# Tail of the attention phase rebalanced: last row group's statistics, expert-weight scaling and split, bias fold, scatter order and pad writes

A Trainium2 kernel in raw Bass, reviewed for correctness before it was run.

## The reference

~~~python
import numpy as np
import jax
import jax.numpy as jnp
def _softmax(x, axis=-1):
    return jax.nn.softmax(x, axis=axis)
def _gelu(x):
    return jax.nn.gelu(x, approximate=True)
def _silu(x):
    return jax.nn.silu(x)
def _sigmoid(x):
    return jax.nn.sigmoid(x)
def _layernorm(x, axis=-1, eps=1e-05):
    m = jnp.mean(x, axis=axis, keepdims=True)
    v = jnp.var(x, axis=axis, keepdims=True)
    return (x - m) / jnp.sqrt(v + eps)
def _scatter_add(tgt, idx, src, axis=0):
    return tgt.at[idx].add(src)
def _segment_sum(src, seg, n):
    return jax.ops.segment_sum(src, seg, n)
kernel_name = 'mk_adj_ffn_d1_adj_r2_eef210'
def setup_inputs(seed: int=0):
    np.random.seed(seed)
    _w = jnp.asarray
    def _rec_inputs():
        import jax
        import jax.numpy as jnp
        _gk = jax.random.key(seed)
        x = -0.0005207 + 1.001 * jax.random.normal(jax.random.fold_in(_gk, 1), (4096, 128), jnp.float32)
        _a = jax.random.bernoulli(jax.random.fold_in(_gk, 2), 0.000976562, (4096, 4096))
        _a = jnp.logical_or(_a, jnp.swapaxes(_a, -1, -2))
        _a = jnp.logical_or(_a, jnp.eye(4096, dtype=bool))
        _af = _a.astype(jnp.float32)
        adj = _af
        return (x, adj)
    x, adj = _rec_inputs()
    def _L0_gnn_setup():
        import jax, jax.numpy as jnp
        import numpy as np
        N = 4096
        IN_DIM = 256
        HID = 128
        REL_DIM = 128
        key = jax.random.key(seed)
        ks = jax.random.split(key, 8)
        s = 1.0 / np.sqrt(IN_DIM)
        return {'relation': jax.random.normal(ks[0], (N, REL_DIM), dtype=jnp.float32), 'context': jax.random.normal(ks[1], (N, IN_DIM), dtype=jnp.float32), 'adj_tensor': jax.random.randint(ks[2], (N, N), 0, 2).astype(jnp.float32), 'W_common': jax.random.normal(ks[3], (HID, IN_DIM), dtype=jnp.float32) * s, 'w_left': jax.random.normal(ks[4], (HID,), dtype=jnp.float32) * (1.0 / np.sqrt(HID)), 'b_left': jax.random.normal(ks[5], (), dtype=jnp.float32) * 0.01, 'w_right': jax.random.normal(ks[6], (HID,), dtype=jnp.float32) * (1.0 / np.sqrt(HID)), 'b_right': jax.random.normal(ks[7], (), dtype=jnp.float32) * 0.01}
    _L0_gnn_all = _L0_gnn_setup()
    _L0_gnn_in = {k: v for k, v in _L0_gnn_all.items() if k in ('context', 'W_common', 'w_left', 'b_left', 'w_right', 'b_right')}
    del _L0_gnn_all
    def _L0_ffn_setup():
        import jax, jax.numpy as jnp
        import numpy as np
        TOP_K = 2
        LN_EPS = 1e-05
        key = jax.random.key(seed)
        ks = jax.random.split(key, 8)
        B, S, D, E, H = (16, 512, 128, 8, 512)
        x = jax.random.normal(ks[0], (B, S, D), dtype=jnp.float32)
        Wr = jax.random.normal(ks[1], (D, E), dtype=jnp.float32) * 0.1
        br = jnp.zeros((E,), dtype=jnp.float32)
        ln_g = jnp.ones((E, D), dtype=jnp.float32)
        ln_b = jnp.zeros((E, D), dtype=jnp.float32)
        W1 = jax.random.normal(ks[2], (E, D, H), dtype=jnp.float32) * (1.0 / np.sqrt(D))
        b1 = jnp.zeros((E, H), dtype=jnp.float32)
        W2 = jax.random.normal(ks[3], (E, H, D), dtype=jnp.float32) * (1.0 / np.sqrt(H))
        b2 = jnp.zeros((E, D), dtype=jnp.float32)
        return {'x': x, 'Wr': Wr, 'br': br, 'ln_g': ln_g, 'ln_b': ln_b, 'W1': W1, 'b1': b1, 'W2': W2, 'b2': b2}
    _L0_ffn_all = _L0_ffn_setup()
    _L0_ffn_in = {k: v for k, v in _L0_ffn_all.items() if k in ('Wr', 'br', 'ln_g', 'ln_b', 'W1', 'b1', 'W2', 'b2')}
    del _L0_ffn_all
    return {'x': x, 'adj': adj, 'L0_gnn_context': _L0_gnn_in['context'], 'L0_gnn_W_common': _L0_gnn_in['W_common'], 'L0_gnn_w_left': _L0_gnn_in['w_left'], 'L0_gnn_b_left': _L0_gnn_in['b_left'], 'L0_gnn_w_right': _L0_gnn_in['w_right'], 'L0_gnn_b_right': _L0_gnn_in['b_right'], 'L0_ffn_Wr': _L0_ffn_in['Wr'], 'L0_ffn_br': _L0_ffn_in['br'], 'L0_ffn_ln_g': _L0_ffn_in['ln_g'], 'L0_ffn_ln_b': _L0_ffn_in['ln_b'], 'L0_ffn_W1': _L0_ffn_in['W1'], 'L0_ffn_b1': _L0_ffn_in['b1'], 'L0_ffn_W2': _L0_ffn_in['W2'], 'L0_ffn_b2': _L0_ffn_in['b2']}
def reference(x, adj, L0_gnn_context, L0_gnn_W_common, L0_gnn_w_left, L0_gnn_b_left, L0_gnn_w_right, L0_gnn_b_right, L0_ffn_Wr, L0_ffn_br, L0_ffn_ln_g, L0_ffn_ln_b, L0_ffn_W1, L0_ffn_b1, L0_ffn_W2, L0_ffn_b2):
    import jax
    import jax.numpy as jnp
    def _L0_gnn_ref(relation, context, adj_tensor, W_common, w_left, b_left, w_right, b_right):
        import jax, jax.numpy as jnp
        import numpy as np
        N = 4096
        IN_DIM = 256
        HID = 128
        REL_DIM = 128
        in_fts = context @ W_common.T
        left = in_fts @ w_left + b_left
        right = in_fts @ w_right + b_right
        logits = left[:, None] + right[None, :]
        logits = jnp.where(logits >= 0, logits, 0.2 * logits)
        logits = jnp.where(adj_tensor <= 0.0, -jnp.inf, logits)
        coefs = jax.nn.softmax(logits, axis=-1)
        x = coefs @ relation
        return jax.nn.relu(x)
    def _L0_ffn_ref(x, Wr, br, ln_g, ln_b, W1, b1, W2, b2):
        import jax, jax.numpy as jnp
        import numpy as np
        TOP_K = 2
        LN_EPS = 1e-05
        B, S, D = x.shape
        N = B * S
        xt = x.reshape(N, D)
        logits = xt @ Wr + br
        probs = jax.nn.softmax(logits, axis=-1)
        top_p, top_idx = jax.lax.top_k(probs, TOP_K)
        weights = top_p / top_p.sum(axis=-1, keepdims=True)
        mu = xt.mean(axis=-1, keepdims=True)
        var = ((xt - mu) ** 2).mean(axis=-1, keepdims=True)
        xn = (xt - mu) * jax.lax.rsqrt(var + LN_EPS)
        xe = xn[None, :, :] * ln_g[:, None, :] + ln_b[:, None, :]
        h = jax.nn.gelu(jnp.einsum('end,edh->enh', xe, W1) + b1[:, None, :], approximate=False)
        y = jnp.einsum('enh,ehd->end', h, W2) + b2[:, None, :]
        y_tok = jnp.transpose(y, (1, 0, 2))
        sel = jnp.take_along_axis(y_tok, top_idx[:, :, None], axis=1)
        out = (weights[:, :, None] * sel).sum(axis=1)
        return out.reshape(B, S, D)
    x = x + _L0_gnn_ref(_layernorm(x, axis=-1), L0_gnn_context, adj, L0_gnn_W_common, L0_gnn_w_left, L0_gnn_b_left, L0_gnn_w_right, L0_gnn_b_right)
    x = x + _L0_ffn_ref(_layernorm(x, axis=-1)[None], L0_ffn_Wr, L0_ffn_br, L0_ffn_ln_g, L0_ffn_ln_b, L0_ffn_W1, L0_ffn_b1, L0_ffn_W2, L0_ffn_b2)[0]
    return x
_drawn_inputs = setup_inputs
def setup_inputs(seed=0):
    import zlib
    import numpy as np
    out = dict(_drawn_inputs(seed))
    spreads = {'L0_ffn_br': (0.0, 0.1),
     'L0_ffn_ln_g': (1.0, 0.2),
     'L0_ffn_ln_b': (0.0, 0.1),
     'L0_ffn_b1': (0.0, 0.1),
     'L0_ffn_b2': (0.0, 0.1)}
    factors = {}
    for name, (base, spread) in spreads.items():
        noise = np.random.default_rng([zlib.crc32(name.encode()), seed]).standard_normal(out[name].shape)
        drawn = base * np.exp(spread * noise) if base else spread * noise
        out[name] = jnp.asarray(drawn.astype(out[name].dtype))
    for name, factor in factors.items():
        out[name] = (out[name] * factor).astype(out[name].dtype)
    return out
~~~

## The kernel before

This version passed the check below.

Parts that the change does not touch are left out, as marked.

~~~python
import concourse.bass as bass
from concourse import mybir
from contextlib import ExitStack
FP32 = mybir.dt.float32
FP32R = mybir.dt.float32r
U32 = mybir.dt.uint32
ALU = mybir.AluOpType
BF16 = mybir.dt.bfloat16
I32 = mybir.dt.int32
ACT = mybir.ActivationFunctionType
AX_X = mybir.AxisListType.X
P = 128
N = 4096
D = 128
T = N // P
KC = 256 // P
IT = 4
G = T // IT
GI = IT * P
JC = 512
C = N // JC
JB = JC // P
RING = 4
NB = N // P
E = 8
H = 512
HB = H // P
DA = D + 1
SLOPE = 0.2
EPS = 1e-5
CT = 4
PAIRS = 6
XT = 8
DEEP = 4
AHEAD = 3
POST_OWN = 26
ACT_OWN = 2
POOL_OWN = 19
PW = D + 2
TR = 2 * P
REGION = N + TR
NT = 40
PADS = E * REGION
SPARE = NT - 2 * N // TR
# ... lines 45 to 62 left out
def build(nc, x, adj, context, W_common, w_left, b_left, w_right, b_right,
          Wr, br, ln_g, ln_b, W1, b1, W2, b2, out):
    ctx = ExitStack()
    with ctx:
        def sb(name, shape, dt=FP32):
            return ctx.enter_context(nc.sbuf_tensor(name, shape, dt))
        def sem(name):
            return ctx.enter_context(nc.semaphore(name))
        routed_rows = nc.dram_tensor("routed_rows", (PADS + SPARE * TR, PW), FP32, kind="Internal").ap()
        results = nc.dram_tensor("results", (2 * N + (E + SPARE) * TR, D), FP32, kind="Internal").ap()
# ... lines 73 to 156 left out
        ps = ctx.enter_context(nc.psum_tensor("psum", [P, 8, 512], FP32))
        SUMS, TURN, Y_T, BETA = 0, 2, 6, 7
# ... lines 159 to 170 left out
        tested, turned, t_ready, masked, p_free = (sem(n) for n in ("adj_tested", "adj_turned", "t_ready", "masked", "p_free"))
        sums_free, first_sums = sem("sums_free"), sem("first_sums_done")
        y_ready, yT_ps, yT_sb, lg_ps, lg_in, lg_exp = (sem(n) for n in ("y_ready", "yT_ps", "yT_sb", "lg_ps", "lg_in", "lg_exp"))
        rden_ok, relu_ok, x_new, stats_ok, norm_ok = (sem(n) for n in ("rden_ok", "relu_ok", "x_new", "stats_ok", "norm_ok"))
        xn_ready, pay_ready, either_ok, rank_ps, slot_ok, scattered = (sem(n) for n in ("xn_ready", "pay_ready", "either_ok", "rank_ps", "slot_ok", "scattered"))
        lnb_ps, bias_ready, table_ok, pads_out = sem("lnb_ps"), sem("bias_ready"), sem("table_ok"), sem("pads_out")
        xs_ld = [sem(f"rows_loaded{k}") for k in range(4)]
        x_turned, xT_sb = sem("x_turned"), sem("xT_sb")
        w1_here, w1_high, w1_split, x_low = sem("w1_here"), sem("w1_high"), sem("w1_split"), sem("x_low")
        w1_there = sem("w1_there")
        h_ps, h_gelu, spares_set, spares_out = sem("h_ps"), sem("h_gelu"), sem("spares_set"), sem("spares_out")
        y_ps, y_bias, y_gated, row_info = sem("y_ps"), sem("y_bias"), sem("y_gated"), sem("row_info")
        sent = [sem(f"result_sent{k}") for k in range(4)]
        res_ld, summed, stored = [sem(f"results_loaded{k}") for k in range(4)], sem("summed"), sem("stored")
        adj_v = adj.rearrange("(g i p) (c j) -> g c p i j", p=P, i=IT, j=JC)
        out_v = out.rearrange("(t p) d -> p t d", p=P)
        context_v = context.rearrange("(t p) k -> p t k", p=P)
        x_v = x.rearrange("(t p) d -> p t d", p=P)
        def steps(engine, body, own=None, per_step=0):
            for q in range(4):
                body(0, q)
# ... lines 192 to 204 left out
        def _(sp):
            def load(g, c):
                sp.dma_start(ring[:, c % RING], adj_v[g, c]).then_inc(adj_ld[c % RING], 16)
            sp.dma_start(wlr[:, 0:1], w_left.rearrange("(h o) -> h o", o=1)).then_inc(ld_small, 16)
            sp.dma_start(wlr[:, 1:2], w_right.rearrange("(h o) -> h o", o=1)).then_inc(ld_small, 16)
            sp.dma_start(wc_sb[:], W_common).then_inc(ld_small, 16)
            for col, b in ((0, b_left), (1, b_right)):
                sp.dma_start(blr[:, col:col + 1], b.rearrange("(a o) -> a o", a=1).broadcast_to([P, 1])).then_inc(ld_small, 16)
            def context_in(k):
                at = slice(CT * k, CT * (k + 1))
                sp.dma_start(ctx_sb[:, at], context_v[:, at]).then_inc(ld_ctx[k], 16)
            def x_in(k):
                at = slice(XT * k, XT * (k + 1))
                sp.dma_start(xt[:, at], x_v[:, at]).then_inc(ld_x[k], 16)
            for k in (0, 3, 1, 4):
                context_in(k)
# ... lines 221 to 229 left out
            load(0, 3)
            sp.wait_ge(spares_set, 1)
            sp.dma_start(routed_rows[PADS:PADS + SPARE * TR].rearrange("(j p) w -> p j w", p=P), padt[:]).then_inc(spares_out, 16)
            def loads(g, last):
                for c in range(C - RING if last else C):
                    sp.wait_ge(tested, g * C + (c + 1))
                    load(g + (1 if c >= C - RING else 0), (c + RING) % C)
            loads(0, False)
            sp.wait_ge(ctxT_ps, PAIRS)
            sp.wait_ge(dots, 1)
            sp.dma_start(w1.rearrange("p (e h) -> p e h", e=E), W1.rearrange("e d h -> d e h")).then_inc(ld_w, 16)
            sp.dma_start(w2.rearrange("p (e k d) -> p e k d", e=E, k=HB), W2.rearrange("e (k p) d -> p e k d", p=P)).then_inc(ld_w, 16)
            with sp.Fori(1, G - 1) as g:
                loads(g, False)
            loads(G - 1, True)
            sp.wait_ge(table_ok, 1)
            for e in range(E):
                at = sp.value_load(pad_at[0:1, e:e + 1], min_val=e * REGION, max_val=e * REGION + N)
                sp.dma_start(routed_rows[bass.ds(at, TR)].rearrange("(a p) w -> p a w", p=P), padt[:, 2 * e:2 * e + 2]).then_inc(pads_out, 16)
            sp.wait_ge(pads_out, 16 * E)
            sp.wait_ge(scattered, 16 * 2 * T)
            def rows_in(h, q):
                if not (isinstance(h, int) and h == 0):
                    sp.wait_ge(row_info, 4 * h + (q - 3))
                at = sp.value_load(table[0:1, 1, bass.ds(4 * h + q, 1)], min_val=0, max_val=PADS + (SPARE - 1) * TR)
                sp.dma_start(xs[:, q], routed_rows[bass.ds(at, TR)].rearrange("(a p) w -> p a w", p=P)).then_inc(xs_ld[q], 16)
            steps(sp, rows_in)
            for q in range(4):
                sp.wait_ge(sent[q], 32 * (NT // 4))
            for k in range(4):
                for o in range(2):
                    sp.dma_start(res[:, o, 8 * k:8 * k + 8],
                                 results[o * N + k * 8 * P:o * N + (k + 1) * 8 * P].rearrange("(t p) d -> p t d", p=P)).then_inc(res_ld[k], 16)
            for k in range(4):
                sp.wait_ge(summed, k + 1)
                sp.dma_start(out_v[:, 8 * k:8 * k + 8], res[:, 0, 8 * k:8 * k + 8]).then_inc(stored, 16)
            sp.wait_ge(stored, 16 * 4)
        @block.gpsimd
        def _(pool):
# ... lines 269 to 277 left out
            for dst, src, op in ((ident, ones, ALU.is_equal), (identb, onesb, ALU.is_equal)):
                nc.gpsimd.affine_select(out=dst[:], in_=src[:], compare_op=op, fill=0.0, base=0,
                                        pattern=[[-1, P]], channel_multiplier=1).then_inc(consts, 1)
            nc.gpsimd.memset(half[:], -0.5).then_inc(consts, 1)
            nc.gpsimd.affine_select(out=before[:], in_=onesb[:], compare_op=ALU.is_gt, fill=0.0, base=0,
                                    pattern=[[1, P]], channel_multiplier=-1).then_inc(consts, 1)
            nc.gpsimd.memset(xh[:, :, D:DA], 1.0).then_inc(consts, 1)
            for t, pattern, base, mult in ((iota8[:], [[1, E]], 0, 0), (region0[:], [[REGION, E]], 0, 0), (carry[:], [[REGION, E]], 0, 0),
                                           (kk[:], [[1, NT]], 0, 0)):
                nc.gpsimd.iota(t, pattern=pattern, base=base, channel_multiplier=mult,
                               allow_small_or_imprecise_dtypes=True).then_inc(consts, 1)
            nc.gpsimd.iota(dest[:], pattern=[[P, T], [N, 2]], base=0, channel_multiplier=1,
                           allow_small_or_imprecise_dtypes=True).then_inc(consts, 1)
            nc.gpsimd.iota(padt[:, :, D], pattern=[[P, 2 * E]], base=2 * N + TR * E, channel_multiplier=1,
                           allow_small_or_imprecise_dtypes=True).then_inc(spares_set, 1)
            def x_rstd(k):
                pool.wait_ge(var_ready, k + 1)
                at = slice(XT * k, XT * (k + 1))
                nc.gpsimd.tensor_tensor(ms[:, 5, at], ms[:, 4, at], half[:, at], ALU.pow).then_inc(rstd_ready, 1)
            pool.wait_ge(consts, 3)
            x_rstd(0)
            pool.wait_ge(rowmax, 1)
            nc.gpsimd.partition_all_reduce(rmax[:, 1:2], rmax[:, 0:1], P, bass.bass_isa.ReduceOp.max).then_inc(allmax, 1)
            def diagonal(g):
                nc.gpsimd.tensor_tensor(diag[:], ident[:].unsqueeze(1).broadcast_to([P, IT, P]),
                                        beta[:, bass.ds(IT * g, IT)].unsqueeze(2).broadcast_to([P, IT, P]), ALU.mult).then_inc(diag_ready, 1)
            pool.wait_ge(beta_ok, 1)
            diagonal(0)
            pool.dma_start(wr_sb[:], Wr).then_inc(ld_bias, 16)
            with nc.allow_non_contiguous_dma(reason="1024 elements each"):
                pool.dma_start(gcol[:], ln_g.rearrange("e d -> d e")).then_inc(ld_bias, 16)
                pool.dma_start(bcol[:], ln_b.rearrange("e d -> d e")).then_inc(ld_bias, 16)
            pool.dma_start(br_row[:], br.rearrange("(a e) -> a e", a=1).broadcast_to([P, E])).then_inc(ld_bias, 16)
            pool.dma_start(b2_row[:], b2.rearrange("(a e) d -> a (e d)", a=1).broadcast_to([P, E * D])).then_inc(ld_bias, 16)
            with nc.allow_non_contiguous_dma(reason="4096 elements"):
                pool.dma_start(b1c[:].rearrange("p (e j) -> p e j", e=E), b1.rearrange("e (j p) -> p e j", p=P)).then_inc(ld_bias, 16)
            for k in range(1, T // XT):
                x_rstd(k)
            def carry_wait(done):
                pool.wait_ge(pool_held, done + 1)
                nc.gpsimd.tensor_tensor(held[:, 0:1], held[:, 0:1], held[:, 0:1], ALU.mult).then_inc(pool_held, 1)
            nc.gpsimd.memset(held[:, 0:1], 0.0).then_inc(pool_held, 1)
            def next_diagonal(g):
                pool.wait_ge(brow_ps, g + 1)
                diagonal(g + 1)
            def moments(g, k):
                v = [post_stats[:, k, :, n] for n in range(6)]
                m = [pm[:, k, n] for n in range(8)]
                pool.wait_ge(stats_ok, 2 * g + (k + 1))
                own.mark(nc.gpsimd.tensor_tensor(m[0], v[1], v[4], ALU.add))
                own(nc.gpsimd.tensor_tensor(m[1], v[1], v[4], ALU.subtract))
                own.mark(nc.gpsimd.tensor_tensor(m[2], v[2], v[5], ALU.add))
                own(nc.gpsimd.tensor_tensor(m[3], m[1], m[1], ALU.mult))
                own.mark(nc.gpsimd.tensor_tensor(m[5], m[0], half[:, 0:IT], ALU.mult))
                own(nc.gpsimd.tensor_tensor(m[4], m[3], quarter_d[:], ALU.mult))
                own(nc.gpsimd.tensor_tensor(m[3], m[4], m[2], ALU.add))
                own(nc.gpsimd.tensor_tensor(m[4], m[3], inverse_d[:], ALU.mult))
                own(nc.gpsimd.tensor_tensor(m[3], m[4], eps[:], ALU.add))
                nc.gpsimd.tensor_tensor(m[6], m[3], half[:, 0:IT], ALU.pow).then_inc(norm_ok, 1)
                pool.wait_ge(norm_ok, 4 * g + (2 * k + 1))
                nc.gpsimd.tensor_tensor(m[7], m[5], m[6], ALU.mult).then_inc(norm_ok, 1)
            def post(g, rows_before=True, diagonal_too=True):
                pool.wait_ge(relu_ok, g + 1)
                nc.gpsimd.tensor_tensor(xt[:, bass.ds(IT * g, IT)], xt[:, bass.ds(IT * g, IT)], y1[:], ALU.add).then_inc(x_new, 1)
                moments(g, 0)
                if diagonal_too:
                    next_diagonal(g + 1)
                if rows_before:
                    pool.wait_ge(scattered, 16 * 2 * IT * g)
                moments(g, 1)
                own(nc.gpsimd.tensor_copy(pay[:, :, :, D], dest[:, bass.ds(IT * g, IT)]))
                pool.wait_ge(xn_ready, g + 1)
                pool.wait_ge(slot_ok, g + 1)
                carry_wait(g)
                for i in range(IT):
                    for k in range(2):
                        pool.indirect_dma_start(out=routed_rows, out_offset=bass.IndirectOffsetOnAxis(ap=slot[:, i, k:k + 1], axis=0),
                                                in_=pay[:, i, k], in_offset=None).then_inc(scattered, 16)
            next_diagonal(0)
            pool.wait_ge(spares_out, 16)
            nc.gpsimd.iota(padt[:, :, D], pattern=[[P, 2 * E]], base=2 * N, channel_multiplier=1,
                           allow_small_or_imprecise_dtypes=True).then_inc(consts, 1)
            post(0, rows_before=False)
            with pool.Fori(1, G - 2) as g:
                own.enter(g - 1, POOL_OWN)
                post(g)
                own.leave(G - 3)
            post(G - 2, diagonal_too=False)
            post(G - 1, diagonal_too=False)
            def send(h, q):
                pool.wait_ge(y_gated, 4 * h + (q + 1))
                carry_wait(4 * h + (q + G))
                for a in range(2):
                    pool.indirect_dma_start(out=results, out_offset=bass.IndirectOffsetOnAxis(ap=dq[:, q, a:a + 1], axis=0),
                                            in_=yo[:, q, a], in_offset=None).then_inc(sent[q], 16)
            steps(pool, send)
        @block.scalar
        def _(act):
            own = Count(act, act_own)
            act.wait_ge(folded, 2)
            nc.scalar.activation(wrows[:].rearrange("p o k -> p (o k)"), ps[:, 4], ACT.Copy).then_inc(rows_sb, 1)
            for n in range(PAIRS):
                act.wait_ge(ctxT_ps, n + 1)
                if n >= 2:
                    act.wait_ge(ctxT_used, n - 1)
                nc.scalar.activation(ctxT[:, n % 2], ps[:, 5 + n % 2], ACT.Copy).then_inc(ctxT_sb, 1)
            act.wait_ge(allmax, 2)
            nc.scalar.activation(uv[:, 0], lr[:, 1], ACT.Exp, bias=rmax[:, 2:3]).then_inc(u_ready, 1)
            nc.scalar.activation(uv[:, 1], lr[:, 1], ACT.Exp, bias=rmax[:, 3:4], scale=SLOPE).then_inc(u_ready, 1)
            act.wait_ge(beta_in, 1)
            nc.scalar.activation(beta[:], lR[:], ACT.Exp, scale=SLOPE - 1.0).then_inc(beta_ok, 1)
            act.wait_ge(u_ready, 3)
            def save_sums(g):
                for k, (s, n) in enumerate(((first_sums, g + 1), (p_free, g * NB + (NB + DEEP)))):
                    act.wait_ge(s, n)
                    nc.scalar.activation(gsum[:, 2 * k:2 * k + 2].rearrange("p b d -> p (b d)"),
                                         ps[:, SUMS + k, 0:2 * DA], ACT.Copy).then_inc(sums_free, 1)
            def post_relu(g):
                act.wait_ge(rden_ok, g + 1)
                for i in range(IT):
                    last = nc.scalar.activation(y1[:, i], gsum[:, i, 0:D], ACT.Relu, scale=rden[:, i:i + 1])
                last.then_inc(relu_ok, 1)
            def post_norm(g):
                act.wait_ge(norm_ok, 4 * g + 2)
                for i in range(IT):
                    last = nc.scalar.activation(y1[:, i], xt[:, bass.ds(IT * g + i, 1)].rearrange("p a d -> p (a d)"), ACT.Identity,
                                                scale=pm[:, 0, 6, i:i + 1], bias=pm[:, 0, 7, i:i + 1])
                last.then_inc(y_ready, 1)
            def post_T(g):
                act.wait_ge(yT_ps, g + 1)
                nc.scalar.activation(yT[:], ps[:, Y_T], ACT.Copy).then_inc(yT_sb, 1)
            def post_tokens(g):
                act.wait_ge(norm_ok, 4 * g + 4)
                for i in range(IT):
                    last = nc.scalar.activation(pay[:, i, 0, 0:D], y1[:, i], ACT.Identity,
                                                scale=pm[:, 1, 6, i:i + 1], bias=pm[:, 1, 7, i:i + 1])
                own(last)
                nc.scalar.activation(pay[:, :, 1, 0:D], pay[:, :, 0, 0:D], ACT.Copy).then_inc(xn_ready, 1)
            def post_exp(g):
                act.wait_ge(lg_in, g + 1)
                nc.scalar.activation(lg[:], lgs[:], ACT.Exp).then_inc(lg_exp, 1)
            services = {2: save_sums, 7: post_relu, 17: post_norm, 21: post_T, 25: post_tokens, 27: post_exp}
            def group(g, before_it):
                act.wait_ge(brow_ps, g + 1)
                if before_it:
                    act.wait_ge(t_ready, g * NB)
                own(nc.scalar.activation(beta_row[:], ps[:, BETA], ACT.Copy))
                for b in range(NB):
                    if before_it and b in services:
                        services[b](g - 1)
                    act.wait_ge(masked, g * NB + (b + 1))
                    nc.scalar.activation(tbuf[:, b % DEEP], beta_row[:], ACT.Relu, bias=uv[:, 2, b:b + 1],
                                         scale=uv[:, 1, b:b + 1]).then_inc(t_ready, 1)
            group(0, False)
            with act.Fori(1, G - 1) as g:
                own.enter(g - 1, ACT_OWN)
                group(g, True)
                own.leave(G - 2)
            group(G - 1, True)
            save_sums(G - 1)
            post_relu(G - 1)
            post_norm(G - 1)
            post_T(G - 1)
            post_tokens(G - 1)
            for e in range(E):
                act.wait_ge(w1_here, e + 1)
                nc.scalar.activation(w1_hi[:, e * H:(e + 1) * H].bitcast(FP32R), w1[:, e * H:(e + 1) * H], ACT.Copy).then_inc(w1_high, 1)
            post_exp(G - 1)
            def turn_out(h, q):
                if not (isinstance(h, int) and 4 * h + q < 2):
                    act.wait_ge(h_ps, 4 * h + (q - 1))
                act.wait_ge(x_turned, 4 * h + (q + 1))
                nc.scalar.activation(xT_hi[:, q % 2], ps[:, psX + q % 2, 0:TR], ACT.Copy).then_inc(xT_sb, 1)
            def gelu(h, q):
                e = act.value_load(table[0:1, 0, bass.ds(4 * h + q, 1)], min_val=0, max_val=E - 1)
                if not (isinstance(h, int) and 4 * h + q < 2):
                    act.wait_ge(y_ps, 4 * h + (q - 1))
                act.wait_ge(h_ps, 4 * h + (q + 1))
                for j in range(HB):
                    last = nc.scalar.activation(hT[:, q % 2, j], ps[:, psH + 2 * (q % 2) + j // 2, (j % 2) * TR:(j % 2 + 1) * TR],
                                                ACT.Gelu, bias=b1c[:, bass.ds(e * HB + j, 1)])
                last.then_inc(h_gelu, 1)
            act.wait_ge(bias_ready, 1)
            act.wait_ge(table_ok, 1)
            turn_out(0, 0)
            turn_out(0, 1)
# ... lines 464 to 469 left out
        def _(dve):
            own = Count(dve, dve_own)
            def centre(a, n):
# ... lines 473 to 479 left out
                own(nc.vector.scalar_tensor_tensor(m[0], m[5], D / 4.0, m[2], ALU.mult, ALU.add))
                nc.vector.tensor_scalar(m[4], m[0], 1.0 / D, EPS, ALU.mult, ALU.add).then_inc(var_ready, 1)
            dve.wait_ge(folded, 1)
            nc.vector.tensor_copy(wck[:].rearrange("p k o -> p (k o)"), ps[:, 1, 0:2 * KC]).then_inc(folded_sb, 1)
            def stats_of(k):
                dve.wait_ge(ld_x[k], 16)
                for t in range(XT * k, XT * (k + 1)):
                    own.mark(nc.vector.bn_stats(stats[:, t], xt[:, t]))
                own.wait()
                centre(XT * k, XT)
            def normal(k):
# ... lines 491 to 518 left out
            dve.wait_ge(u_ready, 1)
            nc.vector.tensor_scalar(uv[:, 2], uv[:, 0], -1.0, None, ALU.mult).then_inc(u_ready, 1)
            def test(g, c, k):
                if k == 0:
                    dve.wait_ge(adj_ld[c % RING], 16 * (g * (C // RING) + (c // RING + 1)))
                    dve.wait_ge(turned, g * NB + (c + 1) * JB)
                at = slice(k * IT // 2, (k + 1) * IT // 2)
                ins = nc.vector.tensor_scalar(mring[:, c % RING, at], ring[:, c % RING, at], 0.0, None, ALU.is_gt)
                if k == 1:
                    ins.then_inc(tested, 1)
            test(0, 0, 0)
            test(0, 0, 1)
# ... lines 531 to 533 left out
            def post_sums(g):
                dve.wait_ge(sums_free, 2 * g + 4)
                nc.vector.reciprocal(rden[:], gsum[:, :, D]).then_inc(rden_ok, 1)
            def post_stats_of(g, k, i):
                if i == 0:
                    dve.wait_ge(y_ready if k else x_new, g + 1)
                    nc.vector.memset(hold[:], 0.0)
                for n in (i, i + 1):
                    ins = nc.vector.bn_stats(post_stats[:, k, n], y1[:, n] if k else xt[:, IT * g + n])
                    own.mark(ins)
                if i == 2:
                    own.wait()
                    nc.vector.memset(hold[:], 0.0).then_inc(stats_ok, 1)
            def post_logits(g):
# ... lines 548 to 550 left out
            def post_logits_max(g):
                own.wait()
                own(nc.vector.tensor_reduce(rtop[:], lg[:], AX_X, ALU.max))
                nc.vector.tensor_tensor(lgs[:], lg[:], rtop[:].unsqueeze(2).broadcast_to([P, IT, E]), ALU.subtract).then_inc(lg_in, 1)
            def post_top(g):
                dve.wait_ge(lg_exp, g + 1)
                nc.vector.memset(hold[:], 0.0)
                for i in range(IT):
                    own.mark(nc.vector.max(top[:, i], lg[:, i]))
            def post_which(g):
                own.wait()
                nc.vector.memset(hold[:], 0.0)
                for i in range(IT):
                    own.mark(nc.vector.max_index(topi[:, i], top[:, i], lg[:, i]))
                own.mark(nc.vector.tensor_tensor(rtop[:], top[:, :, 0], top[:, :, 1], ALU.add))
            def post_chosen(g):
                dve.wait_ge(norm_ok, 4 * g + 4)
                own.wait()
                own.mark(nc.vector.reciprocal(rtop[:], rtop[:]))
                own(nc.vector.tensor_tensor(chosen[:], iota8[:].unsqueeze(1).unsqueeze(1).broadcast_to([P, IT, 2, E]),
                                            topi[:, :, 0:2].unsqueeze(3).broadcast_to([P, IT, 2, E]), ALU.is_equal))
                nc.vector.tensor_tensor(either[:], chosen[:, :, 0], chosen[:, :, 1], ALU.add).then_inc(either_ok, 1)
                own.mark(nc.vector.tensor_tensor(pay[:, :, :, D + 1], top[:, :, 0:2],
                                                 rtop[:].unsqueeze(2).broadcast_to([P, IT, 2]), ALU.mult))
            def post_slots(g):
                dve.wait_ge(rank_ps, g + 1)
                own(nc.vector.tensor_tensor(place[:], ps[:, Y_T, 64:64 + IT * E].rearrange("p (i e) -> p i e", i=IT),
                                            carry[:].unsqueeze(1).broadcast_to([P, IT, E]), ALU.add))
                own.mark(nc.vector.tensor_tensor(carry[:], carry[:], ps[:, Y_T, 64 + IT * E:64 + IT * E + E], ALU.add))
                own.mark(nc.vector.tensor_tensor(picked[:], chosen[:], place[:].unsqueeze(2).broadcast_to([P, IT, 2, E]), ALU.mult))
            def post_slots_out(g):
                own.wait()
                own(nc.vector.tensor_reduce(slotf[:], picked[:], AX_X, ALU.add))
                nc.vector.tensor_copy(slot[:], slotf[:]).then_inc(slot_ok, 1)
            services = {3: post_sums,
                        8: lambda g: post_stats_of(g, 0, 0), 9: lambda g: post_stats_of(g, 0, 2),
                        16: lambda g: post_stats_of(g, 1, 0), 17: lambda g: post_stats_of(g, 1, 2),
                        22: post_logits, 23: post_logits_max, 25: post_top, 26: post_which, 27: post_chosen,
                        30: post_slots, 31: post_slots_out}
            def group(g, first, last):
                for b in range(NB):
                    c = b // JB + 2
                    if b % JB >= 2 and not (last and c >= C):
                        test(g + c // C, c % C, b % JB - 2)
# ... lines 595 to 599 left out
                    elif b in services:
                        services[b](g - 1)
                    dve.wait_ge(turned, g * NB + (b + 1 + DEEP * JB))
                    dve.wait_ge(t_ready, g * NB + (b + 1))
                    dve.wait_ge(p_free, g * NB + (b + 1))
                    nc.vector.scalar_tensor_tensor(pbuf[:, b % DEEP], tbuf[:, b % DEEP], uv[:, 0, b:b + 1],
                                                   ps[:, TURN + b % DEEP].bitcast(BF16)[:, 0:GI],
                                                   ALU.add, ALU.mult).then_inc(masked, 1)
            group(0, True, False)
            dve.wait_ge(ld_bias, 6 * 16)
            dve.wait_ge(consts, 10)
            with dve.Fori(1, G - 1) as g:
                own.enter(g - 1, POST_OWN)
                group(g, False, False)
                own.leave(G - 2)
            group(G - 1, False, True)
            post_sums(G - 1)
            dve.wait_ge(lnb_ps, 1)
            nc.vector.tensor_tensor(b1c[:], b1c[:], ps[:, BETA, 0:E * HB], ALU.add).then_inc(bias_ready, 1)
            for e in range(E):
                at = slice(e * H, (e + 1) * H)
                nc.vector.tensor_scalar(w1[:, at], w1[:, at], gcol[:, e:e + 1], None, ALU.mult).then_inc(w1_here, 1)
            for b in sorted(services):
                if b > 3:
                    services[b](G - 1)
            own(nc.vector.tensor_tensor(ntile[:, 0], carry[:], region0[:], ALU.subtract))
            own(nc.vector.tensor_scalar(ntile_i[:, 0], ntile[:, 0], float(TR - 1), None, ALU.add))
            own.mark(nc.vector.tensor_copy(pad_at[:], carry[:]))
            own(nc.vector.tensor_scalar(ntile_i[:, 1], ntile_i[:, 0], TR.bit_length() - 1, None, ALU.logical_shift_right))
            own(nc.vector.tensor_copy(ntile[:, 1], ntile_i[:, 1]))
            own.mark(nc.vector.tensor_scalar(ntile[:, 2], ntile[:, 1], -float(TR), float(REGION), ALU.mult, ALU.add))
            own(nc.vector.tensor_copy(ntile[:, 3, 0:1], ntile[:, 1, 0:1]))
            for e in range(1, E):
                own(nc.vector.tensor_tensor(ntile[:, 3, e:e + 1], ntile[:, 3, e - 1:e], ntile[:, 1, e:e + 1], ALU.add))
            wideband = [P, E, NT]
            own(nc.vector.tensor_tensor(cmp[:, 0], kk[:].unsqueeze(1).broadcast_to(wideband),
                                        ntile[:, 3].unsqueeze(2).broadcast_to(wideband), ALU.is_ge))
            own(nc.vector.tensor_tensor(cmp[:, 1], cmp[:, 0], ntile[:, 2].unsqueeze(2).broadcast_to(wideband), ALU.mult))
            for k in range(2):
                own.mark(nc.vector.tensor_reduce(tab[:, k], cmp[:, k].rearrange("p e n -> p n e"), AX_X, ALU.add))
            own.wait()
            own.mark(nc.vector.scalar_tensor_tensor(tab[:, 2], kk[:], float(TR), tab[:, 1], ALU.mult, ALU.add))
            own(nc.vector.tensor_scalar(table[:, 0], tab[:, 0], float(E - 1), None, ALU.min))
            nc.vector.tensor_copy(table[:, 1], tab[:, 2]).then_inc(table_ok, 1)
            def fetch_w1(h, q):
                e = dve.value_load(table[0:1, 0, bass.ds(4 * h + q, 1)], min_val=0, max_val=E - 1)
                if not (isinstance(h, int) and 4 * h + q < 2):
                    dve.wait_ge(h_ps, 4 * h + (q - 1))
                nc.vector.tensor_copy(w1e[:, q % 2, 0], w1_hi[:, bass.ds(e * H, H)])
                nc.vector.tensor_copy(w1e[:, q % 2, 1], w1[:, bass.ds(e * H, H)]).then_inc(w1_there, 1)
            def low_part(h, q):
                dve.wait_ge(xT_sb, 4 * h + (q + 1))
                nc.vector.tensor_tensor(xT_lo[:, q % 2], ps[:, psX + q % 2, 0:TR], xT_hi[:, q % 2].bitcast(FP32), ALU.subtract).then_inc(x_low, 1)
            def info(h, q):
                if not (isinstance(h, int) and h == 0):
                    dve.wait_ge(sent[q], 32 * h)
                dve.wait_ge(xs_ld[q], 16 * h + 16)
                nc.vector.tensor_copy(dq[:, q], xs[:, q, :, D])
                nc.vector.tensor_copy(gq[:, q], xs[:, q, :, D + 1]).then_inc(row_info, 1)
            def out_y(h, q):
                e = dve.value_load(table[0:1, 0, bass.ds(4 * h + q, 1)], min_val=0, max_val=E - 1)
                dve.wait_ge(row_info, 4 * h + (q + 1))
                dve.wait_ge(y_ps, 4 * h + (q + 1))
                own(nc.vector.tensor_tensor(yb[:, q % 2], ps[:, psY + q % 2, 0:2 * D].rearrange("p (a d) -> p a d", a=2),
                                            b2_row[:, bass.ds(e * D, D)].unsqueeze(1).broadcast_to([P, 2, D]), ALU.add))
                nc.vector.tensor_tensor(yo[:, q], yb[:, q % 2], gq[:, q].unsqueeze(2).broadcast_to([P, 2, D]), ALU.mult).then_inc(y_gated, 1)
            for e in range(E):
                at = slice(e * H, (e + 1) * H)
                dve.wait_ge(w1_high, e + 1)
                nc.vector.tensor_tensor(w1[:, at].bitcast(FP32R), w1[:, at], w1_hi[:, at], ALU.subtract).then_inc(w1_split, 1)
            dve.wait_ge(w1_split, E)
            for q in range(2):
                fetch_w1(0, q)
                low_part(0, q)
            def step(h, q):
                info(h, q)
                if exists(h, q - 1):
                    out_y(h - (1 if q == 0 else 0), (q - 1) % 4)
                if exists(h, q + 2):
# ... lines 679 to 682 left out
            for k in range(4):
                at = slice(8 * k, 8 * k + 8)
                dve.wait_ge(res_ld[k], 32)
                own(nc.vector.tensor_tensor(res[:, 0, at], res[:, 0, at], res[:, 1, at], ALU.add))
                nc.vector.tensor_tensor(res[:, 0, at], res[:, 0, at], xt[:, at], ALU.add).then_inc(summed, 1)
        @block.tensor
        def _(pe):
# ... lines 690 to 732 left out
            def add_up(g, b):
                pe.wait_ge(masked, g * NB + (b + 1 + DEEP))
                for i in range(IT):
                    if b == 0 and i % 2 == 0:
# ... lines 737 to 761 left out
            def group(g, first, last):
                for b in range(NB):
# ... lines 764 to 766 left out
                    if not first:
                        if b == 17:
                            post_T(g - 1)
                        if b == 19:
                            post_logits(g - 1)
                        if b == 28:
                            post_ranks(g - 1)
                    if b == 20 and not last:
                        beta_rows(g + 1)
                    if last and b >= NB - E:
                        fold(b - (NB - E))
            def fold(e):
                if e == 0:
                    pe.wait_ge(ld_w, 32)
                for j in range(HB):
                    last = nc.tensor.matmul(ps[:, BETA, e * HB + j:e * HB + j + 1],
                                            w1[:, e * H + j * P:e * H + (j + 1) * P], bcol[:, e:e + 1], start=True, stop=True)
                if e == E - 1:
                    last.then_inc(lnb_ps, 1)
            beta_rows(0)
            for b in range(AHEAD):
                turn(0, b)
            group(0, True, False)
            with pe.Fori(1, G - 1) as g:
                group(g, False, False)
            group(G - 1, False, True)
            post_T(G - 1)
            post_logits(G - 1)
# ... lines 795 to 802 left out
            def up(h, q):
                pe.wait_ge(w1_there, 4 * h + (q + 1))
                pe.wait_ge(x_low, 4 * h + (q + 1))
                if not (isinstance(h, int) and 4 * h + q < 2):
# ... lines 807 to 813 left out
            def down(h, q):
# ... lines 815 to 822 left out
                last.then_inc(y_ps, 1)
            pe.wait_ge(table_ok, 1)
            rows_T(0, 0)
            rows_T(0, 1)
# ... lines 827 to 834 left out
_INS = ['x', 'adj', 'L0_gnn_context', 'L0_gnn_W_common', 'L0_gnn_w_left', 'L0_gnn_b_left', 'L0_gnn_w_right',
        'L0_gnn_b_right', 'L0_ffn_Wr', 'L0_ffn_br', 'L0_ffn_ln_g', 'L0_ffn_ln_b', 'L0_ffn_W1', 'L0_ffn_b1',
        'L0_ffn_W2', 'L0_ffn_b2']
def kernel(**inputs):
# ... lines 839 to 843 left out
    for name in _INS:
# ... lines 845 to 848 left out
        args.append(nc.dram_tensor(f"in_{name}", a.shape, mybir.dt.from_np(a.dtype), kind="ExternalInput").ap())
    args.append(nc.dram_tensor("out", (N, D), FP32, kind="ExternalOutput").ap())
# ... lines 851 to 854 left out
~~~

## The change

The change shortens the serial stretch between the last attention group and the expert phase. The layer-norm bias fold on the tensor engine moves to the start of the last group. ScalarE then scales `w1` by `gcol` and takes its high part while that group still runs. For the last group VectorE does the residual add and the moments, leaving only the power to GpSimd, which places it among its remaining scatters. Pad rows go out as soon as the final counts are known, under a new `pads_known` semaphore.

~~~diff
--- before.py
+++ after.py
@@ -176,9 +176,10 @@
         lnb_ps, bias_ready, table_ok, pads_out = sem("lnb_ps"), sem("bias_ready"), sem("table_ok"), sem("pads_out")
         xs_ld = [sem(f"rows_loaded{k}") for k in range(4)]
         x_turned, xT_sb = sem("x_turned"), sem("xT_sb")
         w1_here, w1_high, w1_split, x_low = sem("w1_here"), sem("w1_high"), sem("w1_split"), sem("x_low")
-        w1_there = sem("w1_there")
+        w1_there, last_var, last_bias = sem("w1_there"), sem("last_var"), sem("last_bias")
+        w1_scaled, pads_known = sem("w1_scaled"), sem("pads_known")
         h_ps, h_gelu, spares_set, spares_out = sem("h_ps"), sem("h_gelu"), sem("spares_set"), sem("spares_out")
         y_ps, y_bias, y_gated, row_info = sem("y_ps"), sem("y_bias"), sem("y_gated"), sem("row_info")
         sent = [sem(f"result_sent{k}") for k in range(4)]
         res_ld, summed, stored = [sem(f"results_loaded{k}") for k in range(4)], sem("summed"), sem("stored")
@@ -241,13 +242,14 @@
             sp.dma_start(w2.rearrange("p (e k d) -> p e k d", e=E, k=HB), W2.rearrange("e (k p) d -> p e k d", p=P)).then_inc(ld_w, 16)
             with sp.Fori(1, G - 1) as g:
                 loads(g, False)
             loads(G - 1, True)
-            sp.wait_ge(table_ok, 1)
+            sp.wait_ge(pads_known, 1)
             for e in range(E):
                 at = sp.value_load(pad_at[0:1, e:e + 1], min_val=e * REGION, max_val=e * REGION + N)
                 sp.dma_start(routed_rows[bass.ds(at, TR)].rearrange("(a p) w -> p a w", p=P), padt[:, 2 * e:2 * e + 2]).then_inc(pads_out, 16)
             sp.wait_ge(pads_out, 16 * E)
+            sp.wait_ge(table_ok, 1)
             sp.wait_ge(scattered, 16 * 2 * T)
             def rows_in(h, q):
                 if not (isinstance(h, int) and h == 0):
                     sp.wait_ge(row_info, 4 * h + (q - 3))
@@ -335,25 +337,34 @@
                 own(nc.gpsimd.tensor_tensor(m[3], m[4], eps[:], ALU.add))
                 nc.gpsimd.tensor_tensor(m[6], m[3], half[:, 0:IT], ALU.pow).then_inc(norm_ok, 1)
                 pool.wait_ge(norm_ok, 4 * g + (2 * k + 1))
                 nc.gpsimd.tensor_tensor(m[7], m[5], m[6], ALU.mult).then_inc(norm_ok, 1)
-            def post(g, rows_before=True, diagonal_too=True):
+            def scatter(g, i):
+                for k in range(2):
+                    pool.indirect_dma_start(out=routed_rows, out_offset=bass.IndirectOffsetOnAxis(ap=slot[:, i, k:k + 1], axis=0),
+                                            in_=pay[:, i, k], in_offset=None).then_inc(scattered, 16)
+            def add_to_x(g):
                 pool.wait_ge(relu_ok, g + 1)
                 nc.gpsimd.tensor_tensor(xt[:, bass.ds(IT * g, IT)], xt[:, bass.ds(IT * g, IT)], y1[:], ALU.add).then_inc(x_new, 1)
+            def destinations(g):
+                own(nc.gpsimd.tensor_copy(pay[:, :, :, D], dest[:, bass.ds(IT * g, IT)]))
+                pool.wait_ge(xn_ready, g + 1)
+                pool.wait_ge(slot_ok, g + 1)
+                carry_wait(g)
+            def post(g, rows_before=True, diagonal_too=True):
+                add_to_x(g)
                 moments(g, 0)
                 if diagonal_too:
                     next_diagonal(g + 1)
                 if rows_before:
                     pool.wait_ge(scattered, 16 * 2 * IT * g)
                 moments(g, 1)
-                own(nc.gpsimd.tensor_copy(pay[:, :, :, D], dest[:, bass.ds(IT * g, IT)]))
-                pool.wait_ge(xn_ready, g + 1)
-                pool.wait_ge(slot_ok, g + 1)
-                carry_wait(g)
+                destinations(g)
                 for i in range(IT):
-                    for k in range(2):
-                        pool.indirect_dma_start(out=routed_rows, out_offset=bass.IndirectOffsetOnAxis(ap=slot[:, i, k:k + 1], axis=0),
-                                                in_=pay[:, i, k], in_offset=None).then_inc(scattered, 16)
+                    scatter(g, i)
+            def last_power(k):
+                pool.wait_ge(last_var, k + 1)
+                nc.gpsimd.tensor_tensor(pm[:, k, 6], pm[:, k, 3], half[:, 0:IT], ALU.pow).then_inc(norm_ok, 2)
             next_diagonal(0)
             pool.wait_ge(spares_out, 16)
             nc.gpsimd.iota(padt[:, :, D], pattern=[[P, 2 * E]], base=2 * N, channel_multiplier=1,
                            allow_small_or_imprecise_dtypes=True).then_inc(consts, 1)
@@ -361,10 +372,23 @@
             with pool.Fori(1, G - 2) as g:
                 own.enter(g - 1, POOL_OWN)
                 post(g)
                 own.leave(G - 3)
-            post(G - 2, diagonal_too=False)
-            post(G - 1, diagonal_too=False)
+            add_to_x(G - 2)
+            moments(G - 2, 0)
+            pool.wait_ge(scattered, 16 * 2 * IT * (G - 2))
+            moments(G - 2, 1)
+            destinations(G - 2)
+            scatter(G - 2, 0)
+            scatter(G - 2, 1)
+            scatter(G - 2, 2)
+            last_power(0)
+            scatter(G - 2, 3)
+            pool.wait_ge(scattered, 16 * 2 * IT * (G - 1))
+            last_power(1)
+            destinations(G - 1)
+            for i in range(IT):
+                scatter(G - 1, i)
             def send(h, q):
                 pool.wait_ge(y_gated, 4 * h + (q + 1))
                 carry_wait(4 * h + (q + G))
                 for a in range(2):
@@ -396,19 +420,25 @@
                 act.wait_ge(rden_ok, g + 1)
                 for i in range(IT):
                     last = nc.scalar.activation(y1[:, i], gsum[:, i, 0:D], ACT.Relu, scale=rden[:, i:i + 1])
                 last.then_inc(relu_ok, 1)
-            def post_norm(g):
-                act.wait_ge(norm_ok, 4 * g + 2)
+            def post_norm(g, last=False):
+                if last:
+                    act.wait_ge(last_bias, 1)
+                else:
+                    act.wait_ge(norm_ok, 4 * g + 2)
                 for i in range(IT):
                     last = nc.scalar.activation(y1[:, i], xt[:, bass.ds(IT * g + i, 1)].rearrange("p a d -> p (a d)"), ACT.Identity,
                                                 scale=pm[:, 0, 6, i:i + 1], bias=pm[:, 0, 7, i:i + 1])
                 last.then_inc(y_ready, 1)
             def post_T(g):
                 act.wait_ge(yT_ps, g + 1)
                 nc.scalar.activation(yT[:], ps[:, Y_T], ACT.Copy).then_inc(yT_sb, 1)
-            def post_tokens(g):
-                act.wait_ge(norm_ok, 4 * g + 4)
+            def post_tokens(g, last=False):
+                if last:
+                    act.wait_ge(last_bias, 2)
+                else:
+                    act.wait_ge(norm_ok, 4 * g + 4)
                 for i in range(IT):
                     last = nc.scalar.activation(pay[:, i, 0, 0:D], y1[:, i], ACT.Identity,
                                                 scale=pm[:, 1, 6, i:i + 1], bias=pm[:, 1, 7, i:i + 1])
                 own(last)
@@ -416,34 +446,44 @@
             def post_exp(g):
                 act.wait_ge(lg_in, g + 1)
                 nc.scalar.activation(lg[:], lgs[:], ACT.Exp).then_inc(lg_exp, 1)
             services = {2: save_sums, 7: post_relu, 17: post_norm, 21: post_T, 25: post_tokens, 27: post_exp}
-            def group(g, before_it):
+            def scale_w1(e):
+                act.wait_ge(lnb_ps, e + 1)
+                at = slice(e * H, (e + 1) * H)
+                nc.scalar.activation(w1[:, at], w1[:, at], ACT.Copy, scale=gcol[:, e:e + 1]).then_inc(w1_scaled, 1)
+            def high_w1(e):
+                act.wait_ge(tested, (G - 1) * C + (C - RING + e * H // (IT * JC) + 1))
+                act.wait_ge(w1_scaled, e + 1)
+                at = slice(e * H, (e + 1) * H)
+                nc.scalar.activation(w1_hi[:, at].bitcast(FP32R), w1[:, at], ACT.Copy).then_inc(w1_high, 1)
+            def group(g, before_it, last=False):
                 act.wait_ge(brow_ps, g + 1)
                 if before_it:
                     act.wait_ge(t_ready, g * NB)
                 own(nc.scalar.activation(beta_row[:], ps[:, BETA], ACT.Copy))
                 for b in range(NB):
                     if before_it and b in services:
                         services[b](g - 1)
+                    if last and 12 <= b < 12 + E:
+                        scale_w1(b - 12)
+                    if last and b >= NB - E:
+                        high_w1(b - (NB - E))
                     act.wait_ge(masked, g * NB + (b + 1))
                     nc.scalar.activation(tbuf[:, b % DEEP], beta_row[:], ACT.Relu, bias=uv[:, 2, b:b + 1],
                                          scale=uv[:, 1, b:b + 1]).then_inc(t_ready, 1)
             group(0, False)
             with act.Fori(1, G - 1) as g:
                 own.enter(g - 1, ACT_OWN)
                 group(g, True)
                 own.leave(G - 2)
-            group(G - 1, True)
+            group(G - 1, True, last=True)
             save_sums(G - 1)
             post_relu(G - 1)
-            post_norm(G - 1)
+            post_norm(G - 1, last=True)
             post_T(G - 1)
-            post_tokens(G - 1)
-            for e in range(E):
-                act.wait_ge(w1_here, e + 1)
-                nc.scalar.activation(w1_hi[:, e * H:(e + 1) * H].bitcast(FP32R), w1[:, e * H:(e + 1) * H], ACT.Copy).then_inc(w1_high, 1)
             post_exp(G - 1)
+            post_tokens(G - 1, last=True)
             def turn_out(h, q):
                 if not (isinstance(h, int) and 4 * h + q < 2):
                     act.wait_ge(h_ps, 4 * h + (q - 1))
                 act.wait_ge(x_turned, 4 * h + (q + 1))
@@ -563,9 +603,9 @@
                 for i in range(IT):
                     own.mark(nc.vector.max_index(topi[:, i], top[:, i], lg[:, i]))
                 own.mark(nc.vector.tensor_tensor(rtop[:], top[:, :, 0], top[:, :, 1], ALU.add))
             def post_chosen(g):
-                dve.wait_ge(norm_ok, 4 * g + 4)
+                dve.wait_ge(norm_ok, 4 * g + 3)
                 own.wait()
                 own.mark(nc.vector.reciprocal(rtop[:], rtop[:]))
                 own(nc.vector.tensor_tensor(chosen[:], iota8[:].unsqueeze(1).unsqueeze(1).broadcast_to([P, IT, 2, E]),
                                             topi[:, :, 0:2].unsqueeze(3).broadcast_to([P, IT, 2, E]), ALU.is_equal))
@@ -581,8 +621,30 @@
             def post_slots_out(g):
                 own.wait()
                 own(nc.vector.tensor_reduce(slotf[:], picked[:], AX_X, ALU.add))
                 nc.vector.tensor_copy(slot[:], slotf[:]).then_inc(slot_ok, 1)
+            def low_w1(e):
+                at = slice(e * H, (e + 1) * H)
+                dve.wait_ge(w1_high, e + 1)
+                nc.vector.tensor_tensor(w1[:, at].bitcast(FP32R), w1[:, at], w1_hi[:, at], ALU.subtract).then_inc(w1_split, 1)
+            def post_x(g):
+                dve.wait_ge(relu_ok, g + 1)
+                rows = slice(IT * g, IT * (g + 1))
+                nc.vector.tensor_tensor(xt[:, rows], xt[:, rows], y1[:], ALU.add).then_inc(x_new, 1)
+            def post_moments(g, k):
+                post_stats_of(g, k, 0)
+                post_stats_of(g, k, 2)
+                v = [post_stats[:, k, :, n] for n in range(6)]
+                m = [pm[:, k, n] for n in range(8)]
+                own.mark(nc.vector.tensor_tensor(m[0], v[1], v[4], ALU.add))
+                own.mark(nc.vector.tensor_tensor(m[1], v[1], v[4], ALU.subtract))
+                own(nc.vector.tensor_tensor(m[2], v[2], v[5], ALU.add))
+                own.mark(nc.vector.tensor_scalar(m[5], m[0], -0.5, None, ALU.mult))
+                own(nc.vector.tensor_tensor(m[3], m[1], m[1], ALU.mult))
+                own(nc.vector.scalar_tensor_tensor(m[4], m[3], D / 4.0, m[2], ALU.mult, ALU.add))
+                nc.vector.tensor_scalar(m[3], m[4], 1.0 / D, EPS, ALU.mult, ALU.add).then_inc(last_var, 1)
+                dve.wait_ge(norm_ok, 4 * g + (2 * k + 1))
+                nc.vector.tensor_tensor(m[7], m[5], m[6], ALU.mult).then_inc(last_bias, 1)
             services = {3: post_sums,
                         8: lambda g: post_stats_of(g, 0, 0), 9: lambda g: post_stats_of(g, 0, 2),
                         16: lambda g: post_stats_of(g, 1, 0), 17: lambda g: post_stats_of(g, 1, 2),
                         22: post_logits, 23: post_logits_max, 25: post_top, 26: post_which, 27: post_chosen,
@@ -613,19 +675,22 @@
                 group(g, False, False)
                 own.leave(G - 2)
             group(G - 1, False, True)
             post_sums(G - 1)
-            dve.wait_ge(lnb_ps, 1)
+            dve.wait_ge(lnb_ps, E)
             nc.vector.tensor_tensor(b1c[:], b1c[:], ps[:, BETA, 0:E * HB], ALU.add).then_inc(bias_ready, 1)
-            for e in range(E):
-                at = slice(e * H, (e + 1) * H)
-                nc.vector.tensor_scalar(w1[:, at], w1[:, at], gcol[:, e:e + 1], None, ALU.mult).then_inc(w1_here, 1)
+            post_x(G - 1)
+            for k in range(2):
+                post_moments(G - 1, k)
+                for e in range(4 * k, 4 * k + 4):
+                    low_w1(e)
             for b in sorted(services):
-                if b > 3:
+                if b >= 22:
                     services[b](G - 1)
+            own.wait()
+            nc.vector.tensor_copy(pad_at[:], carry[:]).then_inc(pads_known, 1)
             own(nc.vector.tensor_tensor(ntile[:, 0], carry[:], region0[:], ALU.subtract))
             own(nc.vector.tensor_scalar(ntile_i[:, 0], ntile[:, 0], float(TR - 1), None, ALU.add))
-            own.mark(nc.vector.tensor_copy(pad_at[:], carry[:]))
             own(nc.vector.tensor_scalar(ntile_i[:, 1], ntile_i[:, 0], TR.bit_length() - 1, None, ALU.logical_shift_right))
             own(nc.vector.tensor_copy(ntile[:, 1], ntile_i[:, 1]))
             own.mark(nc.vector.tensor_scalar(ntile[:, 2], ntile[:, 1], -float(TR), float(REGION), ALU.mult, ALU.add))
             own(nc.vector.tensor_copy(ntile[:, 3, 0:1], ntile[:, 1, 0:1]))
@@ -662,12 +727,8 @@
                 dve.wait_ge(y_ps, 4 * h + (q + 1))
                 own(nc.vector.tensor_tensor(yb[:, q % 2], ps[:, psY + q % 2, 0:2 * D].rearrange("p (a d) -> p a d", a=2),
                                             b2_row[:, bass.ds(e * D, D)].unsqueeze(1).broadcast_to([P, 2, D]), ALU.add))
                 nc.vector.tensor_tensor(yo[:, q], yb[:, q % 2], gq[:, q].unsqueeze(2).broadcast_to([P, 2, D]), ALU.mult).then_inc(y_gated, 1)
-            for e in range(E):
-                at = slice(e * H, (e + 1) * H)
-                dve.wait_ge(w1_high, e + 1)
-                nc.vector.tensor_tensor(w1[:, at].bitcast(FP32R), w1[:, at], w1_hi[:, at], ALU.subtract).then_inc(w1_split, 1)
             dve.wait_ge(w1_split, E)
             for q in range(2):
                 fetch_w1(0, q)
                 low_part(0, q)
@@ -772,18 +833,17 @@
                         if b == 28:
                             post_ranks(g - 1)
                     if b == 20 and not last:
                         beta_rows(g + 1)
-                    if last and b >= NB - E:
-                        fold(b - (NB - E))
+                    if last and 2 <= b < 2 + E:
+                        fold(b - 2)
             def fold(e):
                 if e == 0:
                     pe.wait_ge(ld_w, 32)
                 for j in range(HB):
                     last = nc.tensor.matmul(ps[:, BETA, e * HB + j:e * HB + j + 1],
                                             w1[:, e * H + j * P:e * H + (j + 1) * P], bcol[:, e:e + 1], start=True, stop=True)
-                if e == E - 1:
-                    last.then_inc(lnb_ps, 1)
+                last.then_inc(lnb_ps, 1)
             beta_rows(0)
             for b in range(AHEAD):
                 turn(0, b)
             group(0, True, False)
~~~

## The check

The check is the build for the chip, then a run in the instruction-level simulator with its race detector on. The run must end, and the outputs must be finite and agree with the reference within bounds. The ways it can end:

A. it passes
B. a data race: two accesses to the same memory (SBUF, PSUM or DRAM) that nothing orders, a PSUM bank conflict among them
C. a semaphore race: a wait that different increments can meet, or an increment or clear that is not ordered with a wait and can change what the wait sees
D. deadlock or hang: instructions wait on each other for ever, whether the build finds the cycle, the simulator stops, or the run times out
E. NaN or inf turns up in an output or on the way
F. wrong values: finite, but they differ from the reference by more than the check allows
G. a read of memory that was never written or still holds another tile's data, or an access out of bounds
H. the build refuses the kernel: no space, an operand or instruction that the hardware rules do not allow, or a check of the builder such as low-precision accumulation
I. the chip stops the program with an error

## The review, before the run

Constants: G=8, C=8, NB=32, IT=4, E=8, RING=4. The last group is g=7.

**`ps[:, BETA]`, now written at b=2..9 of group 7.** ScalarE reads this bank once per group through `own(...beta_row...)`, before its first `t_ready`. `add_up` waits for `masked`, which VectorE raises after `t_ready`. A fold behind `add_up(7, ·)` is therefore behind the read. The lines that place `add_up` are hidden, but b=2 leaves slack. VectorE reads the bank after `dve.wait_ge(lnb_ps, E)`, and there are now eight increments. No accumulation is open in this bank.

**`w1`.** The chain per expert is:
- `fold(e)` reads it, then `lnb_ps` e+1.
- `scale_w1` writes in place, then `w1_scaled`.
- `high_w1` reads it, then `w1_high`.
- `low_w1` overwrites it, then `w1_split`, on which `fetch_w1` waits for E.

`gcol` and `bcol` reach ScalarE and the tensor engine through VectorE's `ld_bias` wait and later `masked` counts.

**`w1_hi` written during the group.** The `tested` wait shows that it overlays `ring`. A ring slot holds 2048 fp32, so experts 0–3 lie in slot 0 and 4–7 in slot 1. The last tenants are chunks 4 and 5, giving counts 61 and 62. The wait `(G-1)*C + (C-RING + e//4 + 1)` gives exactly these. No load follows into those slots. The declaration is hidden, so this rests on the formula.

**Deadlock in the group.** ScalarE at b=12+e needs the tensor engine at b=2+e, which needs blocks ScalarE issued well before 12. Chunks 4 and 5 are tested at VectorE b=11 and 15, before ScalarE b=24 needs them.

**`norm_ok`.** It is 28 after `moments(6, 1)`. `last_power` adds 2 each time: 30, then 32. VectorE waits for 29 and 31. Could 27+2 satisfy 29 early? No: `destinations(6)` waits for `xn_ready` 7, which ScalarE raises only after `norm_ok` 28. `post_chosen` at 4g+3 still follows GpSimd's `scattered` wait, which precedes `moments(g, 1)`. For g=7 it is 31, after `scattered` 896 = 16·2·4·7.

**`pm` and `post_stats` reused by VectorE.** Half 0: GpSimd's use and ScalarE's read precede `y_ready` 7, awaited at b=16. Half 1: `post_stats` is free by `norm_ok` 27, and `pm` by the 29 wait, behind `xn_ready` 7. Inside `post_moments` each `own(...)` also covers earlier marks; `m[3]` is rewritten only after its reader is waited for.

**`x_new`.** Seven increments come from GpSimd and one from VectorE, which has already awaited 7. `y1` is rewritten only after `last_bias` 1, after `post_x` has read it.

**`pay` and `slot`.** ScalarE writes after `last_bias` 2 and VectorE after 31, both behind `scattered` 896.

**Tail cycle.** `last_power(0)` needs `post_x`, then `relu_ok` 8, and nothing later from GpSimd. `post_exp` ahead of `post_tokens` needs `lg_in`, which needs `yT_sb`, already issued. No cycle.

**Pads.** `carry` is complete before the `pad_at` copy. Pad rows start at the final count, and scatters land below it. They could already overlap in time before the change. `table_ok` is still awaited before `rows_in`.

**Own counts in loops.** GpSimd 2·9+1=19 and ScalarE 2 are unchanged. VectorE's looped services gain no mark. `carry_wait` still runs once per group.

**Numerics.** The moment formula matches GpSimd's, and mean·(−0.5) keeps its sign. The Trainium skill's ScalarE page gives func(scale·in+bias) with a per-partition scale, so Copy with `scale=gcol` is the same fp32 product.

**Least trusted place.** `then_inc(norm_ok, 2)` on a compute instruction: the Trainium skill's overview says compute semaphores go up by 1. DMA increments of 16 show that larger steps are expressible, so a refusal looks unlikely. The hidden `w1_hi` overlay comes next.

A 86%, B 5%, C 2%, D 2%, E 0.5%, F 1.5%, G 0.5%, H 2%, I 0.5%.

Forecast: A

## The result

The version passed the check.

## Which parts matter

Each of these was run through the same check:

- the change without its part at lines 567 to 627 (from `dve.wait_ge(norm_ok, 4 * g + 4)`) of the kernel before: deadlocked ("DeadlockException: Deadlock detected! / simulate(): machine quiescent with 63 timeline(s) still parked — deadlock: /   core 0 I-1487: parked on SemWait { wait: SyncWait { sync_type: semaphore, id: 180, ant_name: Some("last_bias"), wait_mode: sem_ge_imm, wait_value: Some(1), wait_reg: None }, receive_overhead_ns: 8 }")

## Why

The run passed, so no race, deadlock or wrong value appeared for these inputs. The ordering below is read from the code.

**The handshake for the last group.** ScalarE's `post_norm(G - 1, last=True)` follows `post_relu(G - 1)` and starts with `act.wait_ge(last_bias, 1)`. The only increments of `last_bias` are VectorE's, at the end of `post_moments`, called after `post_sums(G - 1)` and `post_x(G - 1)`. Two calls meet the waits for 1 and 2.

The run without the part at lines 567 to 627 removes those calls. It stopped with a timeline parked on `last_bias`, `wait_value: Some(1)`. By the code, VectorE's old tail would also wait for `x_new` 8 while GpSimd's seven `add_to_x` calls give 7, and GpSimd would wait for `last_var`. The quoted text names only the first of these waits.

**No cycle in the full version.**
- `post_x` needs `relu_ok` 8.
- `last_power(0)` needs `last_var` 1 and raises `norm_ok` from 28 to 30, which meets VectorE's wait for 29.
- `last_bias` 1 frees `post_norm`, which raises `y_ready` 8.
- `post_moments(7, 1)` then raises `last_var` 2, and `last_power(1)` raises `norm_ok` to 32, past 31.

GpSimd issues the two powers in that order.

**Reuse of `pm`.** The wait for 29 cannot be met by group 6. `destinations(G - 2)` precedes `last_power(0)` and waits for `xn_ready` 7, which ScalarE raises after `norm_ok` 28 and after reading `pm[:, 1]`. VectorE may then rewrite half 1. The same order also comes through `last_var` 1: it follows `relu_ok` 8, which ScalarE raises behind `post_tokens` of group 6, so it does not rest on `destinations(G - 2)` alone.

**Reuse of `pay`.** `pool.wait_ge(scattered, 16 * 2 * IT * (G - 1))`, that is 896, stands before `last_power(1)`. ScalarE's `pay` writes follow `last_bias` 2 and VectorE's follow `norm_ok` 31, so both come after the old scatters landed. With the two lines exchanged, `pay` could change under a scatter in flight (not run).

**`w1` in place.** `fold(e)` raises `lnb_ps`, `scale_w1` waits for e + 1, `high_w1` waits for `w1_scaled`, and `low_w1` waits for `w1_high`. The increment in `fold` is now made for every e. Left under `e == E - 1`, it would reach 1 against waits up to 8 (not run).

**`w1_hi`.** The `tested` wait is 61 for experts 0 to 3 and 62 for 4 to 7. These are the last tests of ring slots 0 and 1, at VectorE b=11 and 15. That `w1_hi` overlays `ring` is inferred from this formula.

**Pads.** `pads_known` follows `own.wait()` and the copy into `pad_at`. SP still waits for `pads_out`, `table_ok` and `scattered` before `rows_in`.

**Numerics.** VectorE forms `m[5]` with −0.5 and `m[3]` as variance plus `EPS`, as GpSimd does.

The evidence does not settle which other edits are needed. Only one part was left out, and `Count`, the `w1_hi` declaration and the placing of `add_up` are among the lines left out.

## On a chip

The pass shows that the build and simulator accept `then_inc(norm_ok, 2)` on a compute instruction. The Trainium skill's overview page gives compute semaphores a step of 1, so the step of 2 on a chip is left open. Nothing shown covers a chip run of this kernel.

## The review in hindsight

The forecast was right. What decided it was the count on `norm_ok`: 28 after `moments(6, 1)`, then 30 and 32, against waits for 29 and 31, together with the question "Could 27+2 satisfy 29 early?", closed by `xn_ready` 7. The `tested` counts of 61 and 62 closed the other risky place.

One gap is real. The "Tail cycle" paragraph follows only `last_power(0)` and the early `post_exp`. It never follows `last_power(1)` back through `last_var` 2, `y_ready` 8 and `last_bias` 1 to `last_power(0)`, and it never counts the two increments of `last_bias` against the waits for 1 and 2. That chain does end without a cycle, but it is the one on which the run with a part left out parked. The doubt about the step of 2 was reasonable, and the pass answers it for build and simulator.

## What to carry to other kernels

When the last trip of a loop gets its own path across several engines, list each new semaphore with its only producer and count its increments against every wait. The run without VectorE's part parked on exactly such a wait. Then follow the whole ring of waits across the engines in code order, including the second round and not just the first. Where a semaphore is stepped by 2 on one path and by 1 on another, check that an earlier trip's count cannot meet the new wait.
